# Relocating the copy products and the N0 near pairs in the slot lists, with a per-partition mask on the weight build and new ONES/NEAR gather chunks

A Trainium2 kernel in raw Bass, reviewed for correctness before it was run.

## The reference

~~~python
import numpy as np
import jax
import jax.numpy as jnp
def _softmax(x, axis=-1):
    return jax.nn.softmax(x, axis=axis)
def _gelu(x):
    return jax.nn.gelu(x, approximate=True)
def _silu(x):
    return jax.nn.silu(x)
def _sigmoid(x):
    return jax.nn.sigmoid(x)
def _layernorm(x, axis=-1, eps=1e-05):
    m = jnp.mean(x, axis=axis, keepdims=True)
    v = jnp.var(x, axis=axis, keepdims=True)
    return (x - m) / jnp.sqrt(v + eps)
def _scatter_add(tgt, idx, src, axis=0):
    return tgt.at[idx].add(src)
def _segment_sum(src, seg, n):
    return jax.ops.segment_sum(src, seg, n)
kernel_name = 'mk_rec_standalone_d1_rec_r8_6adf0b'
def setup_inputs(seed: int=0):
    np.random.seed(seed)
    _w = jnp.asarray
    def _rec_inputs():
        import jax
        import jax.numpy as jnp
        _rk = jax.random.key(seed)
        r_x = -0.000611745 + 1.00059 * jax.random.normal(jax.random.fold_in(_rk, 1), (512, 39, 64), jnp.float32)
        return r_x
    r_x = _rec_inputs()
    def _L0_rec_setup():
        import jax, jax.numpy as jnp
        import numpy as np
        B, M, D = (1024, 39, 64)
        H1, H2 = (128, 128)
        def _cin_forward(x, Ws):
            x0 = x
            h = x
            outs = []
            for W in Ws:
                h = jnp.einsum('bid,bjd,ijh->bhd', x0, h, W)
                outs.append(h)
            out = jnp.concatenate(outs, axis=1)
            return out.sum(axis=-1)
        key = jax.random.key(seed)
        kx, k0, k1 = jax.random.split(key, 3)
        x = jax.random.normal(kx, (B, M, D), dtype=jnp.float32)
        W0 = jax.random.uniform(k0, (M, M, H1), minval=-0.05, maxval=0.05, dtype=jnp.float32)
        W1 = jax.random.uniform(k1, (M, H1, H2), minval=-0.05, maxval=0.05, dtype=jnp.float32)
        return {'x': x, 'W0': W0, 'W1': W1}
    _L0_rec_all = _L0_rec_setup()
    _L0_rec_in = {k: v for k, v in _L0_rec_all.items() if k in ('W0', 'W1')}
    del _L0_rec_all
    return {'r_x': r_x, 'L0_rec_W0': _L0_rec_in['W0'], 'L0_rec_W1': _L0_rec_in['W1']}
def reference(r_x, L0_rec_W0, L0_rec_W1):
    import jax
    import jax.numpy as jnp
    def _L0_rec_ref(x, W0, W1):
        import jax, jax.numpy as jnp
        import numpy as np
        B, M, D = (1024, 39, 64)
        H1, H2 = (128, 128)
        def _cin_forward(x, Ws):
            x0 = x
            h = x
            outs = []
            for W in Ws:
                h = jnp.einsum('bid,bjd,ijh->bhd', x0, h, W)
                outs.append(h)
            out = jnp.concatenate(outs, axis=1)
            return out.sum(axis=-1)
        return _cin_forward(x, (W0, W1))
    y = _L0_rec_ref(r_x, L0_rec_W0, L0_rec_W1)
    return y
_drawn_inputs = setup_inputs
def setup_inputs(seed=0):
    import zlib
    import numpy as np
    out = dict(_drawn_inputs(seed))
    spreads = {}
    factors = {}
    for name, (base, spread) in spreads.items():
        noise = np.random.default_rng([zlib.crc32(name.encode()), seed]).standard_normal(out[name].shape)
        drawn = base * np.exp(spread * noise) if base else spread * noise
        out[name] = jnp.asarray(drawn.astype(out[name].dtype))
    for name, factor in factors.items():
        out[name] = (out[name] * factor).astype(out[name].dtype)
    return out
~~~

## The kernel before

This version passed the check below.

~~~python
from contextlib import ExitStack
import concourse.bass as bass
from concourse import mybir
F32 = mybir.dt.float32
ALU = mybir.AluOpType
ONE = 20
PLACES = 40
H0 = list(range(20))
H1 = list(range(21, 40))
N0 = list(range(8))
P0 = list(range(8, 20))
P1 = list(range(21, 32))
N1 = list(range(32, 40))
ROWS = 32
ROW0 = (8, 0)
LIST = 230
SLOTS = 115
X_MAIN = 9
X_N1 = 58
X_N0 = 68
X_WORDS = 78
X_PLACES = list(range(11, 20)) + list(range(40)) + list(range(21, 30)) + N1 + [32, 33] + N0 + [0, 1]
EXTRAS = 10
COPY0 = EXTRAS
COPIES = 20
def lists():
    first = [(i, (i - 9 + k) % 20) for i in range(20) for k in range(10)] + [(10 + i, i) for i in range(10)]
    second = [(20 + i, ONE) for i in range(COPIES)] + [(21 + i, 21 + (i + k) % 19) for i in range(19) for k in range(10)]
    both = []
    for main, near in ((first, 32), (second, 0)):
        ends = [[(near + i, near + (i + k) % 8) for i in range(8)]
                + [(near + i, near + i + 4) for i in range(e, e + 2)] for k, e in ((0, 0), (2, 2))]
        both.append(ends[0] + main + ends[1])
    assert len(both[0]) == len(both[1]) == LIST
    return both
def slot_pairs():
    first, second = lists()
    last = LIST - EXTRAS
    return [first[:SLOTS], second[:SLOTS], first[last:] + first[SLOTS:last], second[last:] + second[SLOTS:last]]
def is_extra(which, pair):
    return pair[0] in (N0 if which else N1)
def v_tables():
    names = [("A0", l) for l in H0] + [("AN", l) for l in H0] + [("AX", l) for l in N1]
    names += [("B0", l) for l in H1] + [("BN", l) for l in H1] + [("BX", l) for l in N0] + [("ZERO", 0)]
    return {name: i for i, name in enumerate(names)}
def terms(which, pair):
    table = v_tables()
    a, b = pair
    if b == ONE:
        return [(table["ZERO", 0], 0)]
    both = [(a, b)] if a == b else [(a, b), (b, a)]
    if is_extra(which, pair):
        return [(table["BX" if which else "AX", l], m) for l, m in both]
    kept = P1 if which else P0
    return [(table["AB"[which] + ("0" if m in kept else "N"), l], m) for l, m in both]
V_ROWS = len(v_tables())
ONES = [[(0, ONE - 8, 1, EXTRAS, 105)], [(2, ONE - 8, 1, EXTRAS, 105)], [(3, ONE, 1, EXTRAS, 105)],
        [(1, ONE, 1, COPY0 + COPIES, 85), (1, 0, 20, COPY0 + 19, 1)]]
ONES += [[(1, 0, 20, COPY0 + 1 + 6 * i, 6)] for i in range(3)]
NEAR = [[(0, 24, 8, 0, EXTRAS), (1, 0, 4, 0, EXTRAS)], [(1, 4, 4, 0, EXTRAS), (2, 24, 8, 0, EXTRAS)],
        [(3, 0, 8, 0, EXTRAS)]]
MOVES = sum(len(pieces) for pieces in ONES + NEAR)
def height(pieces):
    return sum(rows * slots for _, _, rows, _, slots in pieces)
def cin_kernel(nc: bass.Bass, x: bass.AP, u_list: bass.AP, w1: bass.AP, v_first: bass.AP, v_second: bass.AP,
               w0_ones: bass.AP, out: bass.AP):
    P, ALL_PAIRS, _ = x.shape
    HID = w1.shape[0]
    HALF = P // 2
    PAIRS = 32
    UNIT = 8
    GROUP = 4
    B = 2 * PAIRS
    BATCHES = ALL_PAIRS // PAIRS
    BATCH_UNITS = PAIRS // UNIT
    UNITS = ALL_PAIRS // UNIT
    GROUPS = ALL_PAIRS // GROUP
    BATCH_GROUPS = PAIRS // GROUP
    BANK = 512
    PROD_RING = 4
    X_RING = 6
    PROD = UNIT * 2 * LIST
    XU = UNIT * X_WORDS
    WORDS = 53120
    DIRECT = HID // 8
    PIECES = 8
    PIECE = HID // PIECES
    W1_LOADS = [(0, 1), (1, 2), (2, 4), (4, 8)]
    IN_BANK = BANK // HID
    MIXED = (SLOTS + IN_BANK - 1) // IN_BANK
    CHUNKS = len(ONES) + len(NEAR)
    ctx = ExitStack()
    with ctx:
        def sem(name):
            return ctx.enter_context(nc.semaphore(name))
        arena = ctx.enter_context(nc.sbuf_tensor("arena", [P, WORDS], F32))
        psum = ctx.enter_context(nc.psum_tensor("psum", [P, 8 * BANK], F32))
        used = [0]
        def take(words):
            at = used[0]
            used[0] += words
            assert used[0] <= WORDS
            return at
        def view(start, *dims, rows=(0, P)):
            return bass.AP(arena, rows[0] * WORDS + start, [[WORDS, rows[1] - rows[0]]] + [[s, n] for s, n in dims])
        def bank_view(start, *dims, rows=(0, P)):
            return bass.AP(psum, rows[0] * 8 * BANK + start,
                           [[8 * BANK, rows[1] - rows[0]]] + [[s, n] for s, n in dims])
        c0 = take(SLOTS * HID)
        s0 = [take(SLOTS * B) for _ in range(2)]
        take(EXTRAS * B)
        prod0 = take(PROD_RING * PROD)
        x0 = take(X_RING * XU)
        w0_ones0 = take(len(ONES) * HID)
        c_near0 = take(len(NEAR) * HID)
        apart0 = take(2 * CHUNKS * B)
        stage0 = take(2 * HID)
        out_sb0 = take(2 * HID)
        v0 = apart0
        assert v0 + V_ROWS * ROWS <= WORDS
        v_second0 = s0[0]
        w0_ones_second0 = v_second0 + V_ROWS * ROWS
        assert w0_ones_second0 + len(ONES) * HID <= s0[1]
        w1_0 = s0[1] + EXTRAS * B
        u0 = w1_0 + PLACES * HID
        u_raw0 = u0 + 2 * LIST
        assert u_raw0 + 4 * LIST <= prod0
        u_loaded = [sem(f"u_loaded{i}") for i in range(2)]
        u_ready = sem("u_ready")
        w1_loaded = [sem(f"w1_loaded{i}") for i in range(len(W1_LOADS))]
        v_loaded = sem("v_loaded")
        v_ready = sem("v_ready")
        out1_loaded = sem("out1_loaded")
        out1_ready = sem("out1_ready")
        direct_filled = sem("direct_filled")
        direct_copied = sem("direct_copied")
        near_moved = sem("near_moved")
        mixed_filled = sem("mixed_filled")
        c_added = sem("c_added")
        x_loaded = [sem(f"x_loaded{i}") for i in range(X_RING)]
        prod_ready = sem("prod_ready")
        filled = sem("filled")
        emptied = sem("emptied")
        apart_moved = [sem(f"apart_moved{i}") for i in range(2)]
        batch_done = sem("batch_done")
        staged = sem("staged")
        out_ready = sem("out_ready")
        out_stored = sem("out_stored")
        PAIR_OF = slot_pairs()
        def mixed_bank(k):
            return k if k < 8 else k % 4
        COUPLES = [4, 6, 0]
        def couple(g):
            return g % 2 if g < BATCH_GROUPS else g % 3
        def last_user(g):
            earlier = [e for e in range(g) if couple(e) == couple(g)]
            return earlier[-1] if earlier else None
        SUMS_BEHIND = {10: 0, 15: 1, 20: 2, 25: 3}
        PRODUCTS_BEHIND = {15: 4, 20: 5, 25: 6}
        block = ctx.enter_context(nc.Block())
        @block.sync
        def _(sp):
            def load_x(u):
                sp.dma_start(view(x0 + u % X_RING * XU, (X_WORDS, UNIT), (1, X_WORDS)),
                             x[:, u * UNIT:(u + 1) * UNIT, :]).then_inc(x_loaded[u % X_RING], 16)
            def load_w1(i):
                words = PLACES * PIECE
                p0, p1 = W1_LOADS[i]
                sp.dma_start(view(w1_0 + p0 * words, (words, p1 - p0), (1, words)), w1[:, p0:p1, :])\
                    .then_inc(w1_loaded[i], 16)
            for which in range(2):
                sp.dma_start(view(u_raw0 + 2 * which * LIST, (1, 2 * LIST)), u_list[which]).then_inc(u_loaded[which], 16)
            load_w1(0)
            sp.wait_ge(u_loaded[1], 16)
            for i in range(1, len(W1_LOADS)):
                load_w1(i)
            sp.wait_ge(w1_loaded[2], 16)
            sp.dma_start(view(v0, (1, V_ROWS * ROWS)), v_first).then_inc(v_loaded, 16)
            sp.dma_start(view(v_second0, (1, V_ROWS * ROWS)), v_second).then_inc(v_loaded, 16)
            sp.wait_ge(w1_loaded[-1], 16)
            for u in range(BATCH_UNITS):
                load_x(u)
            sp.dma_start(view(w0_ones0, (1, len(ONES) * HID)), w0_ones[0]).then_inc(out1_loaded, 16)
            sp.dma_start(view(w0_ones_second0, (1, len(ONES) * HID)), w0_ones[1]).then_inc(out1_loaded, 16)
            for u in range(BATCH_UNITS, X_RING):
                load_x(u)
            sp.wait_ge(c_added, -(-EXTRAS // IN_BANK))
            for i, pieces in enumerate(NEAR):
                at = 0
                for quarter, row, rows, slot, slots in pieces:
                    first = ROWS * quarter + row
                    sp.dma_start(view(c_near0 + i * HID, (1, HID), rows=(at, at + rows * slots)),
                                 view(c0 + slot * HID, (HID, slots), (1, HID), rows=(first, first + rows)))\
                        .then_inc(near_moved, 16)
                    at += rows * slots
            def gather(n):
                sp.wait_ge(emptied, BATCH_GROUPS * (n + 1))
                if n == 0:
                    sp.wait_ge(c_added, MIXED)
                if n >= 2:
                    sp.wait_ge(batch_done, n - 1)
                for i, pieces in enumerate(ONES + NEAR):
                    at = 0
                    for quarter, row, rows, slot, slots in pieces:
                        first = ROWS * quarter + row
                        if quarter >= 2 and slot < EXTRAS:
                            slot += SLOTS
                        sp.dma_start(view(apart0 + (CHUNKS * (n % 2) + i) * B, (1, B), rows=(at, at + rows * slots)),
                                     view(s0[n % 2] + slot * B, (B, slots), (1, B), rows=(first, first + rows)))\
                            .then_inc(apart_moved[n % 2], 16)
                        at += rows * slots
            def store(n):
                sp.wait_ge(out_ready, n + 1)
                sp.dma_start(out[n * B:(n + 1) * B, :], view(out_sb0, (1, 2 * HID), rows=(0, HALF)))\
                    .then_inc(out_stored, 16)
            for u in range(UNITS):
                if u + X_RING < UNITS:
                    sp.wait_ge(filled, 2 * (u + 1))
                    load_x(u + X_RING)
                n, turn = divmod(u, BATCH_UNITS)
                if turn == BATCH_UNITS - 1:
                    gather(n)
                if turn == 2 and n >= 2:
                    store(n - 2)
            for n in range(BATCHES - 2, BATCHES):
                store(n)
            sp.wait_ge(out_stored, 16 * BATCHES)
        @block.vector
        def _(dve):
            add = nc.vector.tensor_tensor
            mult = nc.vector.tensor_tensor
            for which in range(2):
                raw = u_raw0 + 2 * which * LIST
                dve.wait_ge(u_loaded[which], 16)
                add(view(u0 + which * LIST, (1, LIST)), view(raw, (1, LIST)), view(raw + LIST, (1, LIST)), ALU.add)\
                    .then_inc(u_ready, 1)
            dve.wait_ge(v_loaded, 32)
            v = view(v0, (1, V_ROWS * ROWS))
            add(v, v, view(v_second0, (1, V_ROWS * ROWS)), ALU.add).then_inc(v_ready, 1)
            def products(u):
                x, to = x0 + u % X_RING * XU, prod0 + u % PROD_RING * PROD
                dve.wait_ge(x_loaded[u % X_RING], 16 * (u // X_RING + 1))
                if u >= PROD_RING:
                    dve.wait_ge(filled, 2 * (u - PROD_RING + 1))
                T, TO = (X_WORDS, UNIT), (2 * LIST, UNIT)
                second = to + LIST
                main, half = x + X_MAIN, x + X_MAIN + 21
                nc.vector.tensor_copy(view(second + COPY0, TO, (1, COPIES)), view(main + 20, T, (1, COPIES)))
                for at, near in ((to, x + X_N1), (second, x + X_N0)):
                    ends = LIST - EXTRAS
                    mult(view(at, TO, (ends, 2), (1, 8)), view(near, T, (0, 2), (1, 8)), view(near, T, (2, 2), (1, 8)),
                         ALU.mult)
                    mult(view(at + 8, TO, (ends, 2), (1, 2)), view(near, T, (2, 2), (1, 2)),
                         view(near + 4, T, (2, 2), (1, 2)), ALU.mult)
                mult(view(to + EXTRAS, TO, (10, 20), (1, 10)), view(main, T, (1, 20), (0, 10)),
                     view(x, T, (1, 20), (1, 10)), ALU.mult)
                mult(view(to + EXTRAS + 200, TO, (1, 10)), view(main + 10, T, (1, 10)), view(main, T, (1, 10)), ALU.mult)
                mult(view(second + COPY0 + COPIES, TO, (10, 19), (1, 10)), view(half, T, (1, 19), (0, 10)),
                     view(half, T, (1, 19), (1, 10)), ALU.mult).then_inc(prod_ready, 1)
            def take_out(n):
                dve.wait_ge(staged, n + 1)
                if n >= 1:
                    dve.wait_ge(out_stored, 16 * n)
                add(view(out_sb0, (1, 2 * HID), rows=(0, HALF)),
                    bank_view((2 + n % 2) * BANK, (1, 2 * HID), rows=(0, HALF)),
                    view(stage0, (1, 2 * HID), rows=(0, HALF)), ALU.add).then_inc(out_ready, 1)
            products(0)
            products(1)
            dve.wait_ge(out1_loaded, 32)
            w = view(w0_ones0, (1, len(ONES) * HID))
            add(w, w, view(w0_ones_second0, (1, len(ONES) * HID)), ALU.add).then_inc(out1_ready, 1)
            products(2)
            products(3)
            dve.wait_ge(direct_copied, DIRECT)
            for k in range(MIXED):
                words = min(IN_BANK, SLOTS - IN_BANK * k) * HID
                c = view(c0 + k * BANK, (1, words))
                dve.wait_ge(mixed_filled, k + 1)
                add(c, c, bank_view(mixed_bank(k) * BANK, (1, words)), ALU.add).then_inc(c_added, 1)
                if k in PRODUCTS_BEHIND:
                    products(PRODUCTS_BEHIND[k])
            for u in range(BATCH_UNITS + len(PRODUCTS_BEHIND), UNITS):
                n, turn = divmod(u, BATCH_UNITS)
                if turn == 1 and n >= 3:
                    take_out(n - 3)
                products(u)
            for n in range(BATCHES - 3, BATCHES):
                take_out(n)
        @block.scalar
        def _(act):
            for i in range(DIRECT):
                act.wait_ge(direct_filled, i + 1)
                nc.scalar.copy(view(c0 + 8 * i, (4, 2), (HID, SLOTS), (1, 4)),
                               bank_view(i % 4 * 2 * BANK, (BANK, 2), (4, SLOTS), (1, 4))).then_inc(direct_copied, 1)
            def stage(n):
                act.wait_ge(batch_done, n + 1)
                if n >= 1:
                    act.wait_ge(out_ready, n)
                nc.scalar.copy(view(stage0, (1, 2 * HID), rows=(0, HALF)),
                               bank_view((2 + n % 2) * BANK, (1, 2 * HID), rows=(HALF, P))).then_inc(staged, 1)
            act.wait_ge(v_ready, 1)
            act.wait_ge(out1_ready, 1)
            for g in range(GROUPS):
                n, in_batch = divmod(g, BATCH_GROUPS)
                at = COUPLES[couple(g)] * BANK
                if in_batch == 0 and n >= 2:
                    stage(n - 2)
                act.wait_ge(filled, g + 1)
                for odd in range(2):
                    for q in range(2):
                        done = nc.scalar.copy(
                            view(s0[n % 2] + EXTRAS * q * B + 8 * in_batch + 4 * odd, (B, SLOTS), (2, 2), (1, 2),
                                 rows=(HALF * q, HALF * q + HALF)),
                            bank_view(at + 2 * SLOTS * q, (2, SLOTS), (BANK, 2), (1, 2),
                                      rows=(HALF * odd, HALF * odd + HALF)))
                done.then_inc(emptied, 1)
            for n in range(BATCHES - 2, BATCHES):
                stage(n)
        @block.tensor
        def _(pe):
            for i in range(DIRECT):
                if i >= 4:
                    pe.wait_ge(direct_copied, i - 3)
                for k in range(8 * i, 8 * i + 8):
                    piece, at = divmod(k, PIECE)
                    for load, (p0, _) in enumerate(W1_LOADS):
                        if at == 0 and piece == p0:
                            pe.wait_ge(w1_loaded[load], 16)
                    for c in range(4):
                        if k == 0 and c < 2:
                            pe.wait_ge(u_ready, c + 1)
                        done = nc.tensor.matmul(
                            bank_view((i % 4 * 2 + k % 8 // 4) * BANK + k % 4, (4, SLOTS),
                                      rows=(ROWS * c, ROWS * c + ROWS)),
                            view(w1_0 + piece * PLACES * PIECE + ROW0[c % 2] * PIECE + at, (PIECE, ROWS)),
                            view(u0 + c % 2 * LIST + c // 2 * SLOTS, (1, SLOTS)), start=True, stop=True)
                done.then_inc(direct_filled, 1)
            def mixed(k):
                bank = mixed_bank(k)
                if k < 8:
                    pe.wait_ge(direct_copied, DIRECT - 4 + k // 2 + 1)
                else:
                    pe.wait_ge(c_added, k - 8 + 1 if k < 12 else k - 4 + 1)
                first = [True] * 4
                for j in range(IN_BANK * k, min(IN_BANK * k + IN_BANK, SLOTS)):
                    of = [terms(c % 2, PAIR_OF[c][j]) for c in range(4)]
                    for t in range(2):
                        for c in range(4):
                            if t >= len(of[c]):
                                continue
                            row, m = of[c][t]
                            done = nc.tensor.matmul(
                                bank_view(bank * BANK + j % IN_BANK * HID, (1, HID), rows=(ROWS * c, ROWS * c + ROWS)),
                                view(v0 + row * ROWS, (1, ROWS)), view(w1_0 + m * PIECE, (PLACES * PIECE, PIECES), (1, PIECE)),
                                start=first[c], stop=True, skip_group_check=True)
                            first[c] = False
                done.then_inc(mixed_filled, 1)
            def sums(g):
                u, turn = divmod(g, 2)
                before = last_user(g)
                if before is not None:
                    pe.wait_ge(emptied, before + 1)
                else:
                    pe.wait_ge(c_added, COUPLES[couple(g)] + 2 if g < BATCH_GROUPS else MIXED)
                if turn == 0:
                    pe.wait_ge(prod_ready, u + 1)
                for m in range(2):
                    for odd in range(2):
                        pair = GROUP * turn + 2 * odd + m
                        for r in range(2):
                            rows = (HALF * r, HALF * r + HALF)
                            for which in range(2):
                                c = 2 * odd + which
                                done = nc.tensor.matmul(
                                    bank_view((COUPLES[couple(g)] + r) * BANK + m, (2, LIST),
                                              rows=(ROWS * c, ROWS * c + ROWS)),
                                    view(x0 + u % X_RING * XU + pair * X_WORDS + X_MAIN + ROW0[which], (1, ROWS), rows=rows),
                                    view(prod0 + u % PROD_RING * PROD + pair * 2 * LIST + which * LIST, (1, LIST), rows=rows),
                                    start=True, stop=True)
                done.then_inc(filled, 1)
            def weigh(n, turn):
                at = (2 + n % 2) * BANK
                if turn == 0:
                    pe.wait_ge(emptied, BATCH_GROUPS * (n + 1))
                    if n == 0:
                        pe.wait_ge(c_added, MIXED)
                    if n >= 2:
                        pe.wait_ge(out_ready, n - 1)
                each = -(-(SLOTS - EXTRAS) // BATCH_UNITS)
                for j in range(EXTRAS + each * turn, min(EXTRAS + each * turn + each, SLOTS)):
                    side = j % 2
                    nc.tensor.matmul(bank_view(at + HID, (1, HID), rows=(HALF * side, HALF * side + HALF)),
                                     view(s0[n % 2] + j * B, (1, B)), view(c0 + j * HID, (1, HID)),
                                     start=j < EXTRAS + 2, stop=True, skip_group_check=True)
                if turn < BATCH_UNITS - 1:
                    return
                if n == 0:
                    pe.wait_ge(out1_ready, 1)
                    pe.wait_ge(near_moved, 16 * sum(len(pieces) for pieces in NEAR))
                pe.wait_ge(apart_moved[n % 2], 16 * MOVES * (n // 2 + 1))
                for i, pieces in enumerate(ONES + NEAR):
                    side, rows = 1 - i % 2, (0, height(pieces))
                    near = i >= len(ONES)
                    w = c_near0 + (i - len(ONES)) * HID if near else w0_ones0 + i * HID
                    done = nc.tensor.matmul(
                        bank_view(at + HID if near else at, (1, HID), rows=(HALF * side, HALF * side + HALF)),
                        view(apart0 + (CHUNKS * (n % 2) + i) * B, (1, B), rows=rows), view(w, (1, HID), rows=rows),
                        start=False, stop=True, skip_group_check=True)
                done.then_inc(batch_done, 1)
            pe.wait_ge(v_ready, 1)
            for k in range(MIXED):
                mixed(k)
                if k in SUMS_BEHIND:
                    sums(2 * SUMS_BEHIND[k])
                    sums(2 * SUMS_BEHIND[k] + 1)
            for u in range(BATCH_UNITS, UNITS):
                n, turn = divmod(u, BATCH_UNITS)
                sums(2 * u)
                sums(2 * u + 1)
                weigh(n - 1, turn)
            for turn in range(BATCH_UNITS):
                weigh(BATCHES - 1, turn)
def kernel(r_x, L0_rec_W0, L0_rec_W1):
    import numpy as _np
    import concourse.bacc as _bacc
    from concourse import mybir as _mybir
    from concourse.bass_utils import run_bass_kernel_spmd as _run
    x, w0, w1 = (_np.asarray(a) for a in (r_x, L0_rec_W0, L0_rec_W1))
    batch, fields, dim = x.shape
    hid = w0.shape[2]
    f32 = _np.float32
    def field(place):
        return place if place < ONE else place - 1
    by_row = x.reshape(batch // 4, 2, 2, fields, dim).transpose(1, 4, 0, 2, 3).reshape(2 * dim, batch // 2, fields)
    places = _np.ones((2 * dim, batch // 2, PLACES), f32)
    for p in H0 + H1:
        places[:, :, p] = by_row[:, :, field(p)]
    w1_places = _np.zeros((hid, PLACES, w1.shape[2]), f32)
    for p in H0 + H1:
        w1_places[:, p] = w1[field(p)]
    pairs = slot_pairs()
    u_list = _np.zeros((2, hid, 2, LIST), f32)
    for quarter in range(4):
        for j, (a, b) in enumerate(pairs[quarter]):
            if b != ONE:
                u_list[quarter % 2, :, 0, quarter // 2 * SLOTS + j] = w0[field(a), field(b)]
                if a != b:
                    u_list[quarter % 2, :, 1, quarter // 2 * SLOTS + j] = w0[field(b), field(a)]
    w0_ones = _np.zeros((2, 128, len(ONES), hid), f32)
    for i, pieces in enumerate(ONES):
        at = 0
        for quarter, row, rows, slot, slots in pieces:
            for r in range(row, row + rows):
                for a, b in pairs[quarter][slot:slot + slots]:
                    b = r + ROW0[quarter % 2] if b == ONE else b
                    w0_ones[0, at, i] = w0[field(a), field(b)]
                    if a != b:
                        w0_ones[1, at, i] = w0[field(b), field(a)]
                    at += 1
    v = _np.zeros((2, hid, V_ROWS, ROWS), f32)
    for (name, l), row in v_tables().items():
        if name == "ZERO":
            continue
        which = "AB".index(name[0])
        own, far, near, kept = (H1, H0, N0, P1) if which else (H0, H1, N1, P0)
        for r in range(ROWS):
            c = r + ROW0[which]
            if c == ONE:
                continue
            if name[1] == "X":
                full, single = c in near and (c - l) % 2 == 1, False
            elif c in far:
                full, single = True, False
            else:
                full = name[1] == "N" and c in kept and (l not in kept or c > l)
                single = name[1] == "N" and c == l
            if full or single:
                v[0, :, row, r] = w0[field(l), field(c)]
            if full:
                v[1, :, row, r] = w0[field(c), field(l)]
    w1_pieces = w1_places.reshape(hid, PLACES, 8, -1).transpose(0, 2, 1, 3)
    laid_out = (("x", places[:, :, X_PLACES]), ("u_list", u_list.reshape(2, hid, -1)), ("w1", w1_pieces.reshape(hid, 8, -1)),
                ("v_first", v[0].reshape(hid, -1)), ("v_second", v[1].reshape(hid, -1)),
                ("w0_ones", w0_ones.reshape(2, 128, -1)))
    nc = _bacc.Bacc("TRN2", target_bir_lowering=False, num_devices=1)
    arrays, args = {}, []
    for name, a in laid_out:
        a = _np.ascontiguousarray(a)
        arrays[f"in_{name}"] = a
        args.append(nc.dram_tensor(f"in_{name}", a.shape, _mybir.dt.from_np(a.dtype), kind="ExternalInput").ap())
    out_shape = (batch, w0.shape[2] + w1.shape[2])
    args.append(nc.dram_tensor("out", out_shape, _mybir.dt.float32, kind="ExternalOutput").ap())
    cin_kernel(nc, *args)
    r = _run(nc, [arrays], core_ids=[0])
    return r.results[0]["out"]
~~~

## The change

The twenty copy products move into the end slots of the second list. The N0 near pairs move into slots 10 to 29 of quarter 1, so the main accumulation handles them without separate NEAR chunks. Rows of quarter 1 that do not belong to N0 must then carry zero weight there, so a `[P, 1]` mask multiplies the direct part of `c` when the mixed part is added. Gather chunks fall from ten to nine, and the ZERO row and its matmuls disappear.

~~~diff
--- before.py
+++ after.py
@@ -20,46 +20,45 @@
 X_N0 = 68
 X_WORDS = 78
 X_PLACES = list(range(11, 20)) + list(range(40)) + list(range(21, 30)) + N1 + [32, 33] + N0 + [0, 1]
 EXTRAS = 10
-COPY0 = EXTRAS
 COPIES = 20
+FOREIGN = list(range(EXTRAS, EXTRAS + 20))
 def lists():
     first = [(i, (i - 9 + k) % 20) for i in range(20) for k in range(10)] + [(10 + i, i) for i in range(10)]
-    second = [(20 + i, ONE) for i in range(COPIES)] + [(21 + i, 21 + (i + k) % 19) for i in range(19) for k in range(10)]
-    both = []
-    for main, near in ((first, 32), (second, 0)):
-        ends = [[(near + i, near + (i + k) % 8) for i in range(8)]
-                + [(near + i, near + i + 4) for i in range(e, e + 2)] for k, e in ((0, 0), (2, 2))]
-        both.append(ends[0] + main + ends[1])
-    assert len(both[0]) == len(both[1]) == LIST
-    return both
+    second = [(21 + i, 21 + (i + k) % 19) for i in range(19) for k in range(10)]
+    copies = [(20 + i, ONE) for i in range(COPIES)]
+    near = [[[(n + i, n + (i + k) % 8) for i in range(8)] + [(n + i, n + i + 4) for i in range(k, k + 2)]
+             for k in (0, 2)] for n in (0, 32)]
+    first = near[1][0] + first + near[1][1]
+    second = copies[:EXTRAS] + near[0][0] + near[0][1] + second + copies[EXTRAS:]
+    assert len(first) == len(second) == LIST
+    return first, second
 def slot_pairs():
     first, second = lists()
     last = LIST - EXTRAS
     return [first[:SLOTS], second[:SLOTS], first[last:] + first[SLOTS:last], second[last:] + second[SLOTS:last]]
 def is_extra(which, pair):
     return pair[0] in (N0 if which else N1)
 def v_tables():
     names = [("A0", l) for l in H0] + [("AN", l) for l in H0] + [("AX", l) for l in N1]
-    names += [("B0", l) for l in H1] + [("BN", l) for l in H1] + [("BX", l) for l in N0] + [("ZERO", 0)]
+    names += [("B0", l) for l in H1] + [("BN", l) for l in H1] + [("BX", l) for l in N0]
     return {name: i for i, name in enumerate(names)}
 def terms(which, pair):
     table = v_tables()
     a, b = pair
     if b == ONE:
-        return [(table["ZERO", 0], 0)]
+        return []
     both = [(a, b)] if a == b else [(a, b), (b, a)]
     if is_extra(which, pair):
         return [(table["BX" if which else "AX", l], m) for l, m in both]
     kept = P1 if which else P0
     return [(table["AB"[which] + ("0" if m in kept else "N"), l], m) for l, m in both]
 V_ROWS = len(v_tables())
-ONES = [[(0, ONE - 8, 1, EXTRAS, 105)], [(2, ONE - 8, 1, EXTRAS, 105)], [(3, ONE, 1, EXTRAS, 105)],
-        [(1, ONE, 1, COPY0 + COPIES, 85), (1, 0, 20, COPY0 + 19, 1)]]
-ONES += [[(1, 0, 20, COPY0 + 1 + 6 * i, 6)] for i in range(3)]
-NEAR = [[(0, 24, 8, 0, EXTRAS), (1, 0, 4, 0, EXTRAS)], [(1, 4, 4, 0, EXTRAS), (2, 24, 8, 0, EXTRAS)],
-        [(3, 0, 8, 0, EXTRAS)]]
+ONES = [[(0, ONE - 8, 1, EXTRAS, 105), (1, 0, 20, 0, 1)], [(2, ONE - 8, 1, EXTRAS, 105), (1, 0, 20, 1, 1)],
+        [(3, ONE, 1, EXTRAS, 105), (1, 0, 20, 2, 1)], [(1, ONE, 1, FOREIGN[-1] + 1, 85), (1, 0, 20, 3, 2)],
+        [(1, 0, 20, 5, 5)], [(3, 0, 20, 0, 5)], [(3, 0, 20, 5, 5)]]
+NEAR = [[(quarter, 24, 8, 0, EXTRAS)] for quarter in (0, 2)]
 MOVES = sum(len(pieces) for pieces in ONES + NEAR)
 def height(pieces):
     return sum(rows * slots for _, _, rows, _, slots in pieces)
 def cin_kernel(nc: bass.Bass, x: bass.AP, u_list: bass.AP, w1: bass.AP, v_first: bass.AP, v_second: bass.AP,
@@ -115,8 +114,9 @@
         c_near0 = take(len(NEAR) * HID)
         apart0 = take(2 * CHUNKS * B)
         stage0 = take(2 * HID)
         out_sb0 = take(2 * HID)
+        mask0 = take(1)
         v0 = apart0
         assert v0 + V_ROWS * ROWS <= WORDS
         v_second0 = s0[0]
         w0_ones_second0 = v_second0 + V_ROWS * ROWS
@@ -131,8 +131,10 @@
         v_loaded = sem("v_loaded")
         v_ready = sem("v_ready")
         out1_loaded = sem("out1_loaded")
         out1_ready = sem("out1_ready")
+        mask_cleared = sem("mask_cleared")
+        mask_ready = sem("mask_ready")
         direct_filled = sem("direct_filled")
         direct_copied = sem("direct_copied")
         near_moved = sem("near_moved")
         mixed_filled = sem("mixed_filled")
@@ -244,19 +246,20 @@
                     dve.wait_ge(filled, 2 * (u - PROD_RING + 1))
                 T, TO = (X_WORDS, UNIT), (2 * LIST, UNIT)
                 second = to + LIST
                 main, half = x + X_MAIN, x + X_MAIN + 21
-                nc.vector.tensor_copy(view(second + COPY0, TO, (1, COPIES)), view(main + 20, T, (1, COPIES)))
-                for at, near in ((to, x + X_N1), (second, x + X_N0)):
-                    ends = LIST - EXTRAS
+                ends = LIST - EXTRAS
+                nc.vector.tensor_copy(view(second, TO, (ends, 2), (1, EXTRAS)),
+                                      view(main + 20, T, (EXTRAS, 2), (1, EXTRAS)))
+                for at, near, ends in ((to, x + X_N1, ends), (second + EXTRAS, x + X_N0, EXTRAS)):
                     mult(view(at, TO, (ends, 2), (1, 8)), view(near, T, (0, 2), (1, 8)), view(near, T, (2, 2), (1, 8)),
                          ALU.mult)
                     mult(view(at + 8, TO, (ends, 2), (1, 2)), view(near, T, (2, 2), (1, 2)),
                          view(near + 4, T, (2, 2), (1, 2)), ALU.mult)
                 mult(view(to + EXTRAS, TO, (10, 20), (1, 10)), view(main, T, (1, 20), (0, 10)),
                      view(x, T, (1, 20), (1, 10)), ALU.mult)
                 mult(view(to + EXTRAS + 200, TO, (1, 10)), view(main + 10, T, (1, 10)), view(main, T, (1, 10)), ALU.mult)
-                mult(view(second + COPY0 + COPIES, TO, (10, 19), (1, 10)), view(half, T, (1, 19), (0, 10)),
+                mult(view(second + FOREIGN[-1] + 1, TO, (10, 19), (1, 10)), view(half, T, (1, 19), (0, 10)),
                      view(half, T, (1, 19), (1, 10)), ALU.mult).then_inc(prod_ready, 1)
             def take_out(n):
                 dve.wait_ge(staged, n + 1)
                 if n >= 1:
@@ -271,13 +274,21 @@
             add(w, w, view(w0_ones_second0, (1, len(ONES) * HID)), ALU.add).then_inc(out1_ready, 1)
             products(2)
             products(3)
             dve.wait_ge(direct_copied, DIRECT)
+            dve.wait_ge(mask_ready, 1)
             for k in range(MIXED):
-                words = min(IN_BANK, SLOTS - IN_BANK * k) * HID
-                c = view(c0 + k * BANK, (1, words))
+                slots = min(IN_BANK, SLOTS - IN_BANK * k)
+                masked = max(0, min(slots, FOREIGN[-1] + 1 - IN_BANK * k)) if IN_BANK * (k + 1) > FOREIGN[0] else 0
                 dve.wait_ge(mixed_filled, k + 1)
-                add(c, c, bank_view(mixed_bank(k) * BANK, (1, words)), ALU.add).then_inc(c_added, 1)
+                if masked:
+                    c = view(c0 + k * BANK, (1, masked * HID))
+                    done = nc.vector.scalar_tensor_tensor(
+                        c, c, view(mask0, (1, 1)), bank_view(mixed_bank(k) * BANK, (1, masked * HID)), ALU.mult, ALU.add)
+                if masked < slots:
+                    c = view(c0 + k * BANK + masked * HID, (1, (slots - masked) * HID))
+                    done = add(c, c, bank_view(mixed_bank(k) * BANK + masked * HID, (1, (slots - masked) * HID)), ALU.add)
+                done.then_inc(c_added, 1)
                 if k in PRODUCTS_BEHIND:
                     products(PRODUCTS_BEHIND[k])
             for u in range(BATCH_UNITS + len(PRODUCTS_BEHIND), UNITS):
                 n, turn = divmod(u, BATCH_UNITS)
@@ -285,8 +296,15 @@
                     take_out(n - 3)
                 products(u)
             for n in range(BATCHES - 3, BATCHES):
                 take_out(n)
+        @block.gpsimd
+        def _(pool):
+            for value, rows in ((1.0, (0, ROWS)), (0.0, (ROWS, HALF)), (1.0, (HALF, P))):
+                done = nc.gpsimd.memset(view(mask0, (1, 1), rows=rows), value)
+            done.then_inc(mask_cleared, 1)
+            pool.wait_ge(mask_cleared, 1)
+            nc.gpsimd.memset(view(mask0, (1, 1), rows=(ROWS, ROWS + len(N0))), 1.0).then_inc(mask_ready, 1)
         @block.scalar
         def _(act):
             for i in range(DIRECT):
                 act.wait_ge(direct_filled, i + 1)
@@ -458,10 +476,8 @@
                         w0_ones[1, at, i] = w0[field(b), field(a)]
                     at += 1
     v = _np.zeros((2, hid, V_ROWS, ROWS), f32)
     for (name, l), row in v_tables().items():
-        if name == "ZERO":
-            continue
         which = "AB".index(name[0])
         own, far, near, kept = (H1, H0, N0, P1) if which else (H0, H1, N1, P0)
         for r in range(ROWS):
             c = r + ROW0[which]
~~~

## The check

The check is the build for the chip, then a run in the instruction-level simulator with its race detector on. The run must end, and the outputs must be finite and agree with the reference within bounds. The ways it can end:

A. it passes
B. a data race: two accesses to the same memory (SBUF, PSUM or DRAM) that nothing orders, a PSUM bank conflict among them
C. a semaphore race: a wait that different increments can meet, or an increment or clear that is not ordered with a wait and can change what the wait sees
D. deadlock or hang: instructions wait on each other for ever, whether the build finds the cycle, the simulator stops, or the run times out
E. NaN or inf turns up in an output or on the way
F. wrong values: finite, but they differ from the reference by more than the check allows
G. a read of memory that was never written or still holds another tile's data, or an access out of bounds
H. the build refuses the kernel: no space, an operand or instruction that the hardware rules do not allow, or a check of the builder such as low-precision accumulation
I. the chip stops the program with an error

## The review, before the run

**mask0 against the V table (least trusted).** `mask0 = take(1)` comes after `out_sb0`, and then `v0 = apart0`. The new offsets are:
- `apart0` = 49696, length 2·9·64 = 1152.
- `stage0` = 50848 and `out_sb0` = 51104.
- `mask0` = 51360.

`V_ROWS` is 20+20+8+19+19+8 = 94, so the V table covers 94·32 = 3008 words, 49696 to 52703, on all 128 partitions. `mask0` lies inside it, at row 52, column 0. The assert only checks `v0 + V_ROWS * ROWS <= WORDS`. Sharing with `stage0` and `out_sb0` is safe because they are written only after the mixed phase. The mask is written at the start.

The writers of that word are:
- The four Pool memsets. Pool waits only on its own `mask_cleared`.
- SP's `sp.dma_start(view(v0, ...), v_first)`, ordered only behind `u_loaded` and `w1_loaded`.
- DVE's `add(v, v, ...)`, behind `v_loaded`.

`mask_ready` is waited on only by DVE, after `direct_copied`, well past its own add on `v`. Nothing orders the memsets with the DMA or with that add. This is an unordered write against write on one address, and write against read too. PE also reads row 52 as weights.

If the DMA lands last, the mask becomes w0[24,0]+w0[0,24] per partition instead of 1 or 0. Slots 8 to 29 of every quarter would then be scaled wrongly.

**Unwritten PSUM.** `terms` now returns `[]` for copies, so `mixed(0)` and `mixed(1)` issue nothing for c = 1 and 3. DVE still adds the whole bank on 128 partitions. The direct phase wrote only columns 0 to 459 (`(4, SLOTS)`). Columns 460 to 511 on partitions 32–63 and 96–127 were never written, and DVE's add reads them for slots 3 and 7 of `c`. Those words are not used later: `weigh` starts at slot 10, and NEAR reads only quarters 0 and 2. It is still a read of memory that was never written. It occurs after `v_ready`, hence after the conflicting v DMA.

**ONES coverage.** `copies[0]` is `(20, ONE)`, the constant itself. The old chunks started at `COPY0 + 1` and skipped it. The new chunk 0 includes `(1, 0, 20, 0, 1)`. The host fills its weight with `w0[field(20), r]`, and `field(20)` is 19. That adds Σ_r (Σ_d x_r)(w0[19,r]+w0[r,19]) to the first output half. The size is about 8·0.04·√20 ≈ 1.4, against outputs of about 14. This is a wrong value even with the race removed.

**Checked and safe.**
- Product layout: copies go to list positions 0–9 and 220–229, near pairs to 10–19 and 20–29, and H1 pairs start at 30. All agree with `lists()`.
- Mask ranges: k = 2..6 mask four slots, k = 7 masks two, and k ≥ 8 none. BX rows of V are zero outside N0, so masking only the direct part is right in principle.
- First start flags: for c = 1 the first matmul of k = 2 is at slot 10 with `start=True`, and it clears its bank quadrant.
- Heights: chunks are 125, 125, 125, 125, 100, 100, 100, then 80 and 80, all ≤ 128.
- Counts: `near_moved` 32; MOVES = 11 + 2 = 13, so 208 per gather, matched by the wait `16 * MOVES * (n // 2 + 1)`. `c_added` is still incremented once per k through `done`.
- Quarter 3 slots below 10 get `slot += SLOTS` in the gather, matching ScalarE's shifted copy.
- Pool: the second and fourth memsets overlap on partitions 32–39. The wait on `mask_cleared` separates them; only the third memset signals it. The Trainium skill's "GPSIMD Engine Reference" says consecutive Pool instructions are not a barrier between cores, and here the same cores own those partitions.
- `scalar_tensor_tensor` has one SBUF and one PSUM tensor input plus a `[P, 1]` scalar, which looks legal.
- No wait cycle: Pool depends on no other engine.

The race arises at the v load, before the mixed phase and before any output comparison, so it should be reported first.

A 0.02, B 0.70, C 0.01, D 0.01, E 0.09, F 0.09, G 0.05, H 0.02, I 0.01.

Forecast: B.

## The result

The version failed with a data race.

~~~text
RaceCondition: Single-core race (core 0)
WRITE(arena) without proper synchronization with prior op WRITE(arena) which is Pool instruction #5, but this WRITE is only synchronized with Pool instructions through #4. The current op is SDMA packets on HWDGE queue of SP (qSPDynamicHW) engines 0,1,2,3,4,5,6,7,8,9,10,11,12,13,14,15 (#6 on engine 0).
Prior Instruction I-674 :  PL Memset out=[dt.float32@arena_set+51360:[[53120, 32], [1, 1]]] mode=Const constant=1065353216 
Current Instruction I-60 :  SP DMACopy wait:S[w1_loaded2]>=16 out=[dt.float32@arena_set+49696:[[53120, 128], [1, 3008]]] in=[dt.float32@in_v_first_set:[[3008, 128], [1, 3008]]] queue=qSPDynamicHW mode=Copy oob_is_err=True cce_op=AluOpType.bypass single_packet=False ant_dge_precooked=True  update:S[v_loaded]+=16
~~~

## Why

**The cause.** Two lines place the mask inside the V table:

- `mask0 = take(1)` is taken after `out_sb0`.
- `v0 = apart0` lays the V table over everything from `apart0` onwards. The only guard is `assert v0 + V_ROWS * ROWS <= WORDS`.

**The arithmetic.** With nine chunks, `apart0` is at 49696 and holds 2·9·64 = 1152 words. `stage0` follows at 50848, `out_sb0` at 51104 and `mask0` at 51360. `V_ROWS` is 94, so the table covers 94·32 = 3008 words from 49696, up to 52703. The word 51360 is 1664 words in, which is row 52, column 0. The tool prints the same numbers: the memset writes `arena_set+51360`, and the DMA writes 3008 words from `arena_set+49696` on 128 partitions.

**The order of events.** The first trip of the Pool loop writes 1.0 to partitions 0 to 31 (`constant=1065353216` is 1.0). Pool waits for nothing but its own `mask_cleared`. On SP, the load of `v_first` comes after `sp.wait_ge(u_loaded[1], 16)` and `sp.wait_ge(w1_loaded[2], 16)`. Neither semaphore's increment is ordered behind a mask memset. `mask_ready` is waited on only by DVE. The DMA is therefore unordered with the memset, and the tool stops at the DMA. The message names only this first memset; the code leaves the others in the same position.

**Why ordering is no cure.** Both values must be alive at the same time. DVE reads the mask in trips k = 2 to 7 of the mixed loop. PE reads row 52, ("B0", 25), during `mixed`, for pairs such as (21, 25) in slot 34, trip k = 8, and (25, 26) in slot 71, trip k = 17. The table is loaded whole before trip 0, so the weight must survive while DVE reads the mask.

- If the DMA waited for the memsets, this report would go. The mask would then hold w0[24,0]+w0[0,24] after `add(v, v, ...)`.
- If the memsets waited for `v_ready`, they would overwrite a weight that PE uses.

**Smallest repair (not run).** Move `mask0 = take(1)` above `apart0 = take(2 * CHUNKS * B)`. The mask is then at 49696, and the table runs from 49697 to 52704, below `WORDS` = 53120. No other buffer or early alias covers word 49696. This removes the shared word, so it cures the race rather than silencing it. The `mask_cleared` and `mask_ready` semaphores, the memset values and `scalar_tensor_tensor` need no change to remove this report.

**What the evidence does not settle.** The run stopped at this race. Two further points follow from reading the code only:

- `(1, 0, 20, 0, 1)` in `ONES` gathers copy slot 0, the pair `(20, ONE)`, whose product is 1. The host gives it weights from `w0[field(20), ...]`, which is field 19. The earlier version began its copy pieces at `COPY0 + 1` and skipped that slot. This should put a wrong linear term into the first output half, so the moved mask alone would probably not make the kernel pass.
- `terms` returns `[]` for copies. In trips k = 0 and 1, DVE then adds bank columns 460 to 511 on partitions 32–63 and 96–127, which nothing has written. Later code does not use the resulting words of slots 3 and 7. Whether the check objects to them was not run.

## On a chip

Yes, it would do harm: the mask and a V weight are one SBUF word, so whichever write lands last destroys a value that a later instruction needs, and the output would be wrong. This rests on the code's addresses and waits, and on the Trainium skill's "Trainium Architecture — The Big Picture", which says that engines run independently and that unsynchronised access to the same memory is a real hazard; no chip run is shown.

## The review in hindsight

The forecast was right, and the tool's addresses match the review's word for word: 51360 for the mask, and 49696 with 3008 words for the table. The deciding step was to compute every `take` offset after the chunk count changed and compare the new buffer with the `v0 = apart0` alias, instead of trusting the assert, which checks only the arena's end. Listing the writers of that word and what each waits on then gave the unordered pair of Pool memset and `v_first` DMA. Placing that load ahead of the mixed phase correctly put this fault before the unwritten PSUM columns and the extra copy slot.

One thing was left implicit. The review said PE reads row 52, but did not conclude that the mask and the table are live together, so that no semaphore could repair the sharing. Its claims about slot 0 and the unwritten PSUM columns remain untested.

## What to carry to other kernels

When a new buffer is added to a hand-laid arena, compute its offset and compare it with every alias by range, not only with the buffers taken around it. An alias that was safe over late-written buffers can become unsafe when something written early is placed under it. Before adding a semaphore to an unordered pair, check whether both values must be alive at once; if so, ordering alone cannot repair the sharing and the two need separate memory. An assert against the arena's end says nothing about overlap inside it.
